# A change to a kernel

A Trainium2 kernel in raw Bass. Each change is traced through the code before it is run; then its result is given, and at the end why.

## The inputs

From the reference program:

~~~python
kernel_name = 'mk_seq_postln_d1_jaxref_r8_22b9d2'
_drawn_inputs = setup_inputs
def setup_inputs(seed: int=0):
    np.random.seed(seed)
    _w = jnp.asarray
    def _L0_attn_setup():
        import jax, jax.numpy as jnp
        import numpy as np
        B, S, E, H = (8, 128, 128, 16)
        EPS = 0.001
        key = jax.random.key(seed)
        ks = jax.random.split(key, 5)
        x = jax.random.normal(ks[0], (B, S, E), dtype=jnp.float32)
        Wq = jax.random.normal(ks[1], (E, E), dtype=jnp.float32) * 0.02
        Wk = jax.random.normal(ks[2], (E, E), dtype=jnp.float32) * 0.02
        Wv = jax.random.normal(ks[3], (E, E), dtype=jnp.float32) * 0.02
        rel_table = jax.random.normal(ks[4], (2 * S - 1, H), dtype=jnp.float32) * 0.02
        gamma = jnp.ones((E,), dtype=jnp.float32)
        beta = jnp.zeros((E,), dtype=jnp.float32)
        return {'x': x, 'Wq': Wq, 'Wk': Wk, 'Wv': Wv, 'rel_table': rel_table, 'gamma': gamma, 'beta': beta}
    _L0_attn_in = _L0_attn_setup()
    def _L0_ffn_setup():
        import jax, jax.numpy as jnp
        import numpy as np
        TOP_K = 4
        key = jax.random.key(seed)
        ks = jax.random.split(key, 5)
        B, T, D = (2, 128, 128)
        P, PD = (32, 32)
        return {'x': jax.random.normal(ks[0], (B, T, D), dtype=jnp.float32), 'hasher_w': jax.random.normal(ks[1], (PD, D), dtype=jnp.float32) * 0.03, 'keys': jax.random.normal(ks[2], (P, PD), dtype=jnp.float32) * 0.1, 'values_down': jax.random.normal(ks[3], (P, D, PD), dtype=jnp.float32) * 0.01, 'values_up': jax.random.normal(ks[4], (P, PD, D), dtype=jnp.float32) * 0.01, 'scale': jnp.full((1,), 0.1, dtype=jnp.float32)}
    _L0_ffn_in = _L0_ffn_setup()
    _d = {'L0_attn_x': _L0_attn_in['x'], 'L0_attn_Wq': _L0_attn_in['Wq'], 'L0_attn_Wk': _L0_attn_in['Wk'], 'L0_attn_Wv': _L0_attn_in['Wv'], 'L0_attn_rel_table': _L0_attn_in['rel_table'], 'L0_attn_gamma': _L0_attn_in['gamma'], 'L0_attn_beta': _L0_attn_in['beta'], 'L0_ffn_hasher_w': _L0_ffn_in['hasher_w'], 'L0_ffn_keys': _L0_ffn_in['keys'], 'L0_ffn_values_down': _L0_ffn_in['values_down'], 'L0_ffn_values_up': _L0_ffn_in['values_up'], 'L0_ffn_scale': _L0_ffn_in['scale']}
    _x0 = _d['L0_attn_x']
    _d['L0_attn_x'] = jax.random.normal(jax.random.fold_in(jax.random.key(seed), 1), (4, 512, 128), dtype=_x0.dtype)
    del _x0
    return _d
def setup_inputs(seed=0):
    import zlib
    import numpy as np
    out = dict(_drawn_inputs(seed))
    spreads = {'L0_attn_gamma': (1.0, 0.2), 'L0_attn_beta': (0.0, 0.1)}
    factors = {'L0_attn_Wq': 8.0,
     'L0_attn_Wk': 8.0,
     'L0_ffn_hasher_w': 42.005,
     'L0_ffn_keys': 41.407,
     'L0_ffn_values_down': 44.173,
     'L0_ffn_values_up': 40.714}
    for name, (base, spread) in spreads.items():
        noise = np.random.default_rng([zlib.crc32(name.encode()), seed]).standard_normal(out[name].shape)
        drawn = base * np.exp(spread * noise) if base else spread * noise
        out[name] = jnp.asarray(drawn.astype(out[name].dtype))
    for name, factor in factors.items():
        out[name] = (out[name] * factor).astype(out[name].dtype)
    return out
~~~

## The kernel

This version passes the check below. Parts that the changes do not touch are left out, as marked.

~~~python
import concourse.bass as bass
from concourse import mybir
from contextlib import ExitStack
def bass_postln_attention_product_key_ffn(nc, x, w_q, w_k, w_v, rel_table, gamma, beta,
                                          hasher_w, keys, values_down, values_up, ffn_scale, out):
    F32, BF16 = mybir.dt.float32, mybir.dt.bfloat16
    ALU, ACT, AX = mybir.AluOpType, mybir.ActivationFunctionType, mybir.AxisListType
    B, S, E = x.shape
    H = rel_table.shape[1]
    D = E // H
    P = 128
    C = S // P
    J = 4
    G = H // J
    U = G * C
    NE, PD = keys.shape
    NJ = P // PD
    FJ = NE // NJ
    PAIRS, HALF_TILE = G // 2, 16
    TOPK = 4
    PARTS = 3
    TERMS = PARTS * PARTS * D
    SHIFT_ROW = 96
    SCORE_SCALE = float(E) ** -0.5
# ... lines 25 to 30 left out
    EPS_ATTENTION, EPS_LN = 1e-3, 1e-5
# ... lines 32 to 38 left out
    with ctx:
# ... lines 40 to 43 left out
        def sem(name):
            return ctx.enter_context(nc.semaphore(name))
        ident, ident_bf = sb("ident", [P, P]), sb("ident_bf", [P, P], BF16)
        minus_half, zeros = sb("minus_half", [P, C]), sb("zeros", [P, NE])
        wq_sb, wk_sb, wv_sb = sb("wq_sb", [P, E]), sb("wk_sb", [P, E]), sb("wv_sb", [P, E])
        gamma_sb, beta_sb = sb("gamma_sb", [P, E]), sb("beta_sb", [P, E])
        hasher_sb, keys_sb, keys_t = sb("hasher_sb", [PD, E]), sb("keys_sb", [NE, PD]), sb("keys_t", [PD, NE])
        sim_w = sb("sim_w", [P, NE])
        down_sb = sb("down_sb", [P, NE, PD])
        up_sb = sb("up_sb", [P, FJ, E])
        scale_sb, half_scale = sb("scale_sb", [P, 1]), sb("half_scale", [P, 1])
        rel_win = sb("rel_win", [P, NWIN // P, P])
        rel_t = sb("rel_t", [P, NWIN])
        x_sb = sb("x_sb", [P, B, C, E])
# ... lines 58 to 67 left out
        probs = sb("probs", [P, 2, J, S])
        o_sb = sb("o_sb", [P, S])
        rsum = sb("rsum", [P, C, J, 2])
        attn = sb("attn", [P, C, E])
        bias_t = sb("bias_t", [P, 2, S])
        bias_v = sb("bias_v", [P, C, H, B, D])
        z = sb("z", [P, C, E])
        stats, mv = sb("stats", [P, C, 6]), sb("mv", [P, C, 2])
        late_stats, late_mv = sb("late_stats", [P, C, 6]), sb("late_mv", [P, C, 2])
        late_veps, late_rstd = sb("late_veps", [P, C]), sb("late_rstd", [P, C])
        veps, rstd = sb("veps", [P, C]), sb("rstd", [P, C])
        x1, x1_t = sb("x1", [P, C, E]), sb("x1_t", [P, S])
        sim, top = sb("sim", [P, C, NE]), sb("top", [P, C, 8])
        sdiff, sexp = sb("sdiff", [P, C, NE]), sb("sexp", [P, C, NE])
        above, ties, rank = sb("above", [P, C, NE]), sb("ties", [P, C, NE]), sb("rank", [P, C, NE])
        keep, mask, wexp = sb("keep", [P, C, NE]), sb("mask", [P, C, NE]), sb("wexp", [P, C, NE])
        n_above, wsum, winv, wscale = sb("n_above", [P, C]), sb("wsum", [P, C]), sb("winv", [P, C]), sb("wscale", [P, C])
        w_tok, w_res = sb("w_tok", [P, C, NE]), sb("w_res", [P, C, NE])
# ... lines 86 to 88 left out
        tanh_sb = sb("tanh_sb", [P, 3, S])
        hid = sb("hid", [P, FJ, S])
        y, y_out = sb("y", [P, C, E]), sb("y_out", [P, C, E])
        st_ps = pb("st_ps", [P, 3, S])
        sm_ps = pb("sm_ps", [P, 2, S])
        ov_ps = pb("ov_ps", [P, S])
        mi_ps = pb("mi_ps", [P, S])
        si_ps = pb("si_ps", [P, S])
        stack_dram = nc.dram_tensor("stack_dram", [B, 2, H, D * PARTS * PARTS, S], BF16, kind="Internal").ap()
# ... lines 98 to 114 left out
        scores_ready, probs_ready, pv_done = sem("scores_ready"), sem("probs_ready"), sem("pv_done")
        sm_ready, max_ready = sem("sm_ready"), sem("max_ready")
        shift_chain, shift_split = sem("shift_chain"), sem("shift_split")
        v_ready, o_copied, rsum_ready = sem("v_ready"), sem("o_copied"), sem("rsum_ready")
        xb_ready = sem("xb_ready")
        misc_ready, misc_done, hidden_made = sem("misc_ready"), sem("misc_done"), sem("hidden_made")
        side_ready, side_done = sem("side_ready"), sem("side_done")
        dve_step, pool_step, act_step = sem("dve_step"), sem("pool_step"), sem("act_step")
# ... lines 123 to 128 stand in the diff
            if t == 0 and u < C:
                return [divmod(k, C) for k in range(EARLY + u * (C + 1), EARLY + (u + 1) * (C + 1))]
            return [(u + LEAD, c) for c in range(C) if more or u + LEAD < U]
        JOBS = {0: (["up0", "up1"], ["o1"]), 1: (["up2", "up3"], []), 2: (["shift1", "up4"], ["up5"]),
                3: (["up6"], ["up7"]), 4: ([], []), 5: ([], ["x1t"]),
                6: (["shift2", "sim"], ["down0"]), 7: ([], ["down1"]), 8: ([], ["o0", "down2"]),
                9: (["shift3"], ["down3"]), 10: ([], ["wt", "down4"]), 11: (["w0"], ["down5", "w1"]),
# ... lines 136 to 141 stand in the diff
        def is_misc(n):
            return n[:2] != "up" and n not in SIDE
        def is_kept(n):
            return is_misc(n) and n[:4] != "down"
        def is_side(n):
            return n in SIDE
        FIRST, SECOND, EVERY, LAST_ONE, TAIL = ((True, False, True, False), (True, True, True, False), (True,) * 4,
                                                (True, True, False, True), (False, True, False, True))
        KINDS = [FIRST, SECOND] + [EVERY] * (B - 3) + [LAST_ONE, TAIL]
        def here(n, attention, experts, more, late):
            if n in SPREAD and not attention:
# ... lines 153 to 159 stand in the diff
            before = 0 if counted is is_side else 1
            before += sum(counted(n) for kind in KINDS[:t] for n in jobs_of(kind))
            if t == B + 1:
                return before + 1
            names = jobs_of(KINDS[t])
            return before + sum(counted(n) for n in names[:names.index(name) + 1])
        def shift_job(t, g, counted):
            if g:
# ... lines 168 to 181 stand in the diff
            return next(n for n in range(1, 5) if score_bank((k - n) % (U * J)) == score_bank(k))
        DVE_STEPS = ["astats", "amv", "bstats", "bmv", "top", "above", "ties", "n_above", "rank", "keep", "mask",
                     "wexp", "wsum", "winv", "wscale", "w"]
        LATE_STEPS = ["cstats", "cmv"]
        POOL_STEPS = ["bias", "aeps", "acentre", "apow", "ascale", "gamma", "resid", "beps", "bcentre", "bpow",
                      "bscale", "sdiff"]
        LATE_POOL = ["ceps", "ccentre", "cpow"]
        ACT_STEPS = ["tanh0", "tanh1", "sexp"] + [f"tanh{j}" for j in range(2, FJ)]
# ... lines 190 to 203 stand in the diff
            return [(st_ps[:, 0, :], st_ps[:, 2, :]), (st_ps[:, 1, :], st_ps[:, 0, :])][(g - CG) % 2]
        def split_count(b, a):
            return 2 * (b - 1) + a + 1
        def is0(t):
            return t == 0
# ... lines 209 to 216 stand in the diff
            def load_slice(t, g):
                if not is0(t):
                    sp.wait_ge(scores_ready, (t - 1) * (J * U) + J * C * (g + 1))
# ... lines 220 to 289 left out
            def store(f):
                sp.wait_ge(y_made, f + 1)
# ... lines 292 to 299 stand in the diff
                n, m = t * G + g, neg_max[:, g % 2, :]
                pool.wait_ge(max_ready, n * (J * C) + J * C)
                if not (is0(t) and g == 0):
                    pool.wait_ge(misc_ready, shift_job(t, g - 1, is_misc) if g else shift_job(t - 1, G - 1, is_misc))
# ... lines 304 to 319 left out
            def norm(f, k, eps, dst, src, centre=True):
                made, done = (late_step, late_pool) if k == "c" else (dve_step, pool_step)
                m, v, scale = (late_mv, late_veps, late_rstd) if k == "c" else (mv, veps, rstd)
                pool.wait_ge(made, dve_at(f, k + "mv"))
                apart(pool)
                nc.gpsimd.tensor_scalar(v[:], m[:, :, 1], eps, None, ALU.add).then_inc(done, 1)
                if centre:
                    nc.gpsimd.tensor_tensor(dst, src, m[:, :, 0:1].to_broadcast([P, C, E]), ALU.subtract) \
                        .then_inc(done, 1)
                pool.wait_ge(done, pool_at(f, k + "eps"))
                nc.gpsimd.tensor_tensor(scale[:], v[:], minus_half[:], ALU.pow).then_inc(done, 1)
                if centre:
                    pool.wait_ge(done, pool_at(f, k + "pow"))
                    return nc.gpsimd.tensor_tensor(dst, dst, scale[:].unsqueeze(2).to_broadcast([P, C, E]), ALU.mult)
            def weigh(f, t, j):
                pool.wait_ge(hidden_made, hidden_count(f, j))
                if t < B:
                    pool.wait_ge(side_done, job(t, f"w{j}", is_side))
                else:
                    pool.wait_ge(tail_copied, TAIL_POOL.index(j) + 1)
                nc.gpsimd.tensor_tensor(hid[:, j], hid[:, j], w_rows[:, j], ALU.mult).then_inc(weighed, 1)
            def split_weights(f):
                pool.wait_ge(dve_step, dve_at(f, "w"))
                if f:
                    pool.wait_ge(side_ready, job(f, "wt", is_side))
                    apart(pool)
                nc.gpsimd.tensor_copy(w_parts[:, :, 0, :], w_tok[:]).then_inc(w_chain, 1)
                pool.wait_ge(w_chain, f * 3 + 1)
                nc.gpsimd.tensor_sub(w_res[:], w_tok[:], w_parts[:, :, 0, :]).then_inc(w_chain, 1)
                pool.wait_ge(w_chain, f * 3 + 2)
                nc.gpsimd.tensor_copy(w_parts[:, :, 1, :], w_res[:]).then_inc(w_chain, 1)
                pool.wait_ge(w_chain, f * 3 + 3)
                nc.gpsimd.tensor_sub(w_parts[:, :, 2, :], w_res[:], w_parts[:, :, 1, :]).then_inc(w_split, 1)
# ... lines 353 to 399 left out
            def round_(t, attention, experts, more, late):
# ... lines 401 to 403 left out
                if experts and attention:
                    pool.wait_ge(misc_done, job(t, f"o{PAIRS - 1}", is_kept))
                    nc.gpsimd.tensor_tensor(z[:].rearrange("p c (h d) -> p c h d", d=D),
                                            attn[:].rearrange("p c (h d) -> p c h d", d=D),
# ... lines 408 to 418 stand in the diff
                                            ALU.mult).then_inc(pool_step, 1)
                    pool.wait_ge(pool_step, pool_at(f, "gamma"))
                    nc.gpsimd.tensor_tensor(z[:], z[:], x_sb[:, f], ALU.add).then_inc(pool_step, 1)
                    if late:
                        pool.wait_ge(side_done, job(t, f"up{FJ - 1}", is_side))
                    norm(f, "b", EPS_LN, x1[:], z[:]).then_inc(pool_step, 1)
# ... lines 425 to 430 left out
                if experts:
                    pool.wait_ge(dve_step, dve_at(f, "top"))
                    nc.gpsimd.tensor_tensor(sdiff[:], sim[:], top[:, :, 0:1].to_broadcast([P, C, NE]),
                                            ALU.subtract).then_inc(pool_step, 1)
                if attention:
                    if more:
                        fetch_values(t + 1, 1)
# ... lines 438 to 444 stand in the diff
                        fetch_values(t + 1, 2)
                        split_shift(t + 1, 0)
                    if experts:
                        for j in range(FJ // 2, FJ):
                            weigh(f, t, j)
            def late_norm(f):
# ... lines 451 to 457 stand in the diff
                return nc.scalar.activation(dst, src, ACT.Copy, scale=scale)
            def middle_parts(b):
                for a in range(2):
                    act.wait_ge(*((last_resid, a + 1) if b == B - 1 else (resid_made, 2 * b + a + 1)))
                    copy(parts[:, b, a, 1, :], resid[:, b % 2, a]).then_inc(mid_made if b else first_mid, 1)
# ... lines 463 to 534 left out
            def expert_copy(t, name):
# ... lines 536 to 547 left out
                elif name in SPREAD:
                    j = int(name[1:])
                    act.wait_ge(side_ready, job(t, name, is_side))
                    if t > 1:
                        act.wait_ge(weighed, hidden_count(f - 1, j))
                    copy(w_rows[:, j], si_ps[:]).then_inc(side_done, 1)
# ... lines 554 to 560 stand in the diff
                        if name.startswith("shift") and here(name, attention, experts, more, late):
                            shift_copy(*((t, int(name[5:])) if name != "shift0" else (t + 1, 0)))
# ... lines 563 to 565 left out
                for u in range(U):
                    before, behind = jobs_at((attention, experts, more, late), u)
# ... lines 568 to 575 left out
                    if u == 8 and experts:
                        act.wait_ge(pool_step, pool_at(t - 1, "sdiff"))
                        nc.scalar.activation(sexp[:], sdiff[:], ACT.Exp).then_inc(act_step, 1)
                    if attention:
# ... lines 580 to 588 stand in the diff
            def resids(b):
# ... lines 590 to 612 left out
            def attend(t, n, in_round):
                name = f"o{n}"
                if is_side(name):
                    dve.wait_ge(side_ready, job(in_round, name, is_side))
                else:
                    dve.wait_ge(misc_ready, job(in_round, name, is_misc))
                bank, done = (si_ps, side_done) if is_side(name) else (mi_ps, misc_done)
                o = bank[:].rearrange("p (c j k w) -> p c j k w", c=C, j=J, k=2)
                nc.vector.reciprocal(rsum[:], o[:, :, :, :, D]).then_inc(rsum_ready, 1)
                dve.wait_ge(rsum_ready, t * PAIRS + n + 1)
                for k in range(2):
                    g = 2 * n + k
                    i = nc.vector.tensor_tensor(attn[:, :, g * J * D:(g + 1) * J * D].rearrange("p c (j d) -> p c j d", d=D),
# ... lines 626 to 631 stand in the diff
                into, _, done = norm_buffers(k)
                for c in chunks:
                    i = nc.vector.bn_stats(into[:, c, :], src[:, c, :])
                if c == C - 1:
                    i.then_inc(done, 1)
            def mv_of(f, k):
                of, into, done = norm_buffers(k)
                dve.wait_ge(done, dve_at(f, k + "stats"))
                apart(dve)
                for c in range(C):
                    i = nc.vector.bn_aggr(into[:, c, :], of[:, c, :])
                i.then_inc(done, 1)
            def after(f, name):
                dve.wait_ge(dve_step, dve_at(f, name))
            def step(i):
                i.then_inc(dve_step, 1)
            def flat(a):
# ... lines 649 to 692 stand in the diff
                elif at == (2, 0):
                    stats_of(f, "a", z, SECOND_HALF)
                elif at == (2, 1):
                    mv_of(f, "a")
                elif at == ((3, 1) if late else (4, 2)):
                    dve.wait_ge(pool_step, pool_at(f, "resid"))
                    stats_of(f, "b", z, FIRST_HALF)
                elif at == ((3, 2) if late else (4, 3)):
# ... lines 701 to 707 stand in the diff
                        i = nc.vector.max(top[:, c, :], sim[:, c, :])
                    step(i)
                elif at == (7, 1):
                    after(f, "top")
                    fourth = top[:, :, TOPK - 1:TOPK].to_broadcast([P, C, NE])
# ... lines 713 to 743 left out
                elif at == (9, 3):
# ... lines 745 to 754 stand in the diff
                nc.vector.scalar_tensor_tensor(out=flat(y), in0=flat(x1), scalar=2.0, in1=si_ps[:],
                                               op0=ALU.mult, op1=ALU.add).then_inc(side_done, 1)
            def late_stats_of(f, in_round, chunks=range(C)):
                dve.wait_ge(side_done, job(in_round, f"up{FJ - 1}", is_side))
                stats_of(f, "c", y, chunks)
            def round_(t, attention, experts, more, late):
                for u in range(U):
                    maxima = maxima_of(t, u, more) if attention else []
                    for s in range(C):
                        for pos_c in maxima[s:s + 1] if s < C - 1 else maxima[s:]:
# ... lines 765 to 770 stand in the diff
                            elif (u, s) in ((4, 1), (4, 2)):
                                late_stats_of(t - 2, t, FIRST_HALF if s == 1 else SECOND_HALF)
                            elif (u, s) == (4, 3):
                                mv_of(t - 2, "c")
# ... lines 775 to 792 stand in the diff
        @block.tensor
        def _(pe):
# ... lines 795 to 841 left out
            def values(t, u):
                n, g, kc = t * U + u, u // C, u % C
                if kc == 0:
# ... lines 845 to 852 stand in the diff
                i.then_inc(pv_done, 1)
            def turn(dst, src, idn):
                return nc.tensor.transpose(dst, src, idn)
            def up(f, j, in_round):
                if j == 0:
# ... lines 858 to 873 stand in the diff
                    up(t - 2, int(name[2:]), t)
                    return
                bank, ready = (si_ps, side_ready) if is_side(name) else (mi_ps, misc_ready)
                if is_side(name):
# ... lines 878 to 894 stand in the diff
                    for c in range(C):
                        i = turn(bank[:, c * P:(c + 1) * P], o_sb[:, c * P:(c + 1) * P], ident[:])
                elif name.startswith("shift"):
                    g = int(name[5:])
# ... lines 899 to 909 stand in the diff
                    for c in range(C):
# ... lines 911 to 918 left out
                elif name in SPREAD:
                    pe.wait_ge(side_done, job(t, "wt", is_side))
                    i = spread_weights(bank[:, :], int(name[1:]))
                else:
# ... lines 923 to 929 stand in the diff
                return nc.tensor.matmul(bank, spread[:, j].rearrange("r n p -> r (n p)"), w_t[:], start=True, stop=True)
# ... lines 931 to 989 left out
            def round_(t, attention, experts, more, late):
                kind = (attention, experts, more, late)
                def jobs(half):
                    for name in half:
                        if here(name, *kind):
# ... lines 995 to 1002 stand in the diff
                            maximum_scores(t, *pos_c)
# ... lines 1004 to 1018 left out
                    score(3)
# ... lines 1020 to 1033 stand in the diff
    import numpy as np
    import concourse.bacc as bacc
# ... lines 1036 to 1042 left out
        args.append(nc.dram_tensor(name, a.shape, _mybir.dt.from_np(a.dtype), kind="ExternalInput").ap())
# ... lines 1044 to 1047 left out
~~~

## The check

Each version is built for the chip and then run in the instruction-level simulator with its race detector on. The run must end, and the outputs must be finite and agree with the reference within bounds. A version can fail by a data race, a semaphore race, a deadlock, NaN or inf, wrong values, a read of memory that it has not written, or a refusal by the build. The simulator fills memory that was never written with NaN and refuses most reads of bytes that still belong to an earlier tile.

## Change 1, to the kernel above

~~~diff
--- before.py
+++ after.py
@@ -123,6 +123,8 @@
         spread_made, w_split, w_chain = sem("spread_made"), sem("w_split"), sem("w_chain")
         tail_spread, tail_copied = sem("tail_spread"), sem("tail_copied")
         tail_made, late_step, late_pool = sem("tail_made"), sem("late_step"), sem("late_pool")
+        tail_down, tail_normed = sem("tail_down"), sem("tail_normed")
+        tail_up, tail_y, half_made = sem("tail_up"), sem("tail_y"), sem("half_made")
         weighed, tail_weighed = sem("weighed"), sem("tail_weighed")
         y_made, y_stored = sem("y_made"), sem("y_stored")
         def maxima_of(t, u, more):
@@ -136,6 +138,7 @@
                 12: (["w2"], ["down6", "w3"]), 13: (["w4"], ["down7", "w5"]), 14: (["shift0", "w6"], []),
                 15: ([], ["w7"])}
         SHORT_JOBS = {**JOBS, 5: ([], []), 6: (["x1t", "shift2"], ["sim", "down0"])}
+        TAIL_JOBS = {0: (["o1"], [f"up{j}" for j in range(FJ)]), 5: ([], ["x1t"]), 6: (["sim"], []), 11: ([], ["wt"])}
         OWN = ("shift0", "shift1", "shift2", "shift3", "o0")
         SPREAD = tuple(f"w{j}" for j in range(FJ))
         SIDE = ("x1t", "sim", "o0", "wt", f"up{FJ - 1}") + SPREAD
@@ -153,7 +156,7 @@
                 return False
             return (late if n[:2] == "up" else attention if n in OWN else experts) and (more or n != "shift0")
         def jobs_at(kind, u):
-            return (SHORT_JOBS if kind == SECOND else JOBS).get(u, ([], []))
+            return (SHORT_JOBS if kind == SECOND else TAIL_JOBS if kind == TAIL else JOBS).get(u, ([], []))
         def jobs_of(kind):
             return [n for u in range(U) for half in jobs_at(kind, u) for n in half if here(n, *kind)]
         def job(t, name, counted):
@@ -168,14 +171,20 @@
                 return job(t, f"shift{g}", counted)
             return 1 if is0(t) else job(t - 1, "shift0", counted)
         FIRST_HALF, SECOND_HALF = range(C // 2), range(C // 2, C)
-        TAIL_VECTOR = [j for j in range(FJ) if j % 3 != 2]
-        TAIL_POOL = [j for j in range(FJ) if j % 3 == 2]
+        TAIL_VECTOR, TAIL_POOL = [0, 1, 3, 4, 6, 7], [2, 5]
+        TAIL_DOWN = [0, 1, 2, 3, 7, 4, 5, 6]
+        CHUNKED = 3
         def hidden_count(f, j):
-            return f * FJ + (j + 1)
-        def down_bank(t, j):
-            return st_ps[:, j % 3, :] if t == B else mi_ps[:, :]
+            return f * FJ + (TAIL_DOWN.index(j) if f == B - 1 else j) + 1
+        def tail_down_bank(j):
+            return sm_ps[:, j // 4, :] if j % 4 == 3 else st_ps[:, j % 4, :]
+        def tail_tanh(j):
+            return probs[:, j // J, j % J, :]
+        def tail_y_bank(c, width=S // 2):
+            first = c % 2 * P
+            return (si_ps[:, first:first + width] if c < C // 2 else st_ps[:, 0, first:first + width])
         def tail_bank(j):
-            return [ov_ps[:, :], sm_ps[:, 0, :], sm_ps[:, 1, :], mi_ps[:, :]][j % 4]
+            return [ov_ps[:, :], mi_ps[:, :], sm_ps[:, 0, :], sm_ps[:, 1, :]][j % 4]
         def score_bank(k):
             return 1 if k == U * J - 1 else k % 3
         def scores_since(k):
@@ -190,14 +199,16 @@
         def dve_at(f, name):
             names = LATE_STEPS if name in LATE_STEPS else DVE_STEPS
             return f * len(names) + (names.index(name) + 1)
-        POOL_TAIL, LATE_POOL_TAIL = ["aeps", "apow", "beps", "bpow", "sdiff"], ["ceps", "cpow"]
+        POOL_TAIL, LATE_POOL_TAIL = ["aeps", "apow", "beps", "bpow"], ["ceps", "cpow"]
         def pool_at(f, name):
-            tail = f == B - 1
             if name in LATE_POOL:
-                return f * len(LATE_POOL) + ((LATE_POOL_TAIL if tail else LATE_POOL).index(name) + 1)
-            return f * len(POOL_STEPS) + ((POOL_TAIL if tail else POOL_STEPS).index(name) + 1)
+                if f < B - 2:
+                    return f * len(LATE_POOL) + (LATE_POOL.index(name) + 1)
+                return (B - 2) * len(LATE_POOL) + (f - (B - 2)) * len(LATE_POOL_TAIL) + (LATE_POOL_TAIL.index(name) + 1)
+            return f * len(POOL_STEPS) + ((POOL_TAIL if f == B - 1 else POOL_STEPS).index(name) + 1)
+        ACT_TAIL = ["tanh0", "sexp"] + [f"tanh{j}" for j in TAIL_DOWN[1:]]
         def act_at(f, name):
-            return f * len(ACT_STEPS) + (ACT_STEPS.index(name) + 1)
+            return f * len(ACT_STEPS) + ((ACT_TAIL if f == B - 1 else ACT_STEPS).index(name) + 1)
         def prep_banks(b):
             return [(st_ps[:, 0, :], st_ps[:, 1, :], st_ps[:, 2, :]), (ov_ps[:, :], mi_ps[:, :], si_ps[:, :])][b % 2]
         def bias_banks(g):
@@ -209,8 +220,10 @@
         def apart(engine):
             engine.sem_inc(waits_met, 1)
         def rounds(engine, round_):
-            for t, kind in enumerate(KINDS):
+            for t, kind in enumerate(KINDS[:-1]):
                 round_(t, *kind)
+        def half_of(rows, half):
+            return rows[half * (S // 2):(half + 1) * (S // 2)].rearrange("(c p) e -> p c e", p=P)
         block = ctx.enter_context(nc.Block())
         @block.sync
         def _(sp):
@@ -292,8 +305,11 @@
                 apart(sp)
                 sp.dma_start(out[f].rearrange("(c p) e -> p c e", p=P), y_out[:]).then_inc(y_stored, 16)
             rounds(sp, round_)
-            store(B - 1)
-            sp.wait_ge(y_stored, 16 * B + 1)
+            store(B - 2)
+            sp.wait_ge(y_made, B)
+            apart(sp)
+            sp.dma_start(half_of(out[B - 1], 0), y_out[:, 0:C // 2]).then_inc(y_stored, 16)
+            sp.wait_ge(y_stored, 16 * (B + 1) + 1)
         @block.gpsimd
         def _(pool):
             def split_shift(t, g):
@@ -408,11 +424,7 @@
                                             bias_v[:, :, :, f, :], ALU.add).then_inc(pool_step, 1)
                 if attention:
                     split_shift(t, 1)
-                if experts and not attention:
-                    norm(f, "a", EPS_ATTENTION, None, None, centre=False)
-                    norm(f, "b", EPS_LN, None, None, centre=False)
-                    late_norm(t - 2)
-                elif experts:
+                if experts:
                     norm(f, "a", EPS_ATTENTION, z[:], z[:]).then_inc(pool_step, 1)
                     pool.wait_ge(pool_step, pool_at(f, "ascale"))
                     nc.gpsimd.tensor_tensor(z[:], z[:], gamma_sb[:].unsqueeze(1).to_broadcast([P, C, E]),
@@ -438,7 +450,7 @@
                     split_shift(t, 3)
                 if experts:
                     split_weights(f)
-                    for j in range(FJ // 2) if attention else TAIL_POOL:
+                    for j in range(FJ // 2):
                         weigh(f, t, j)
                 if attention:
                     if more:
@@ -451,7 +463,20 @@
                 pool.wait_ge(y_stored, f * 16 + 1)
                 norm(f, "c", EPS_LN, y_out[:], y[:]).then_inc(y_made, 1)
             rounds(pool, round_)
-            norm(B - 1, "c", EPS_LN, None, None, centre=False)
+            f = B - 1
+            norm(f, "a", EPS_ATTENTION, None, None, centre=False)
+            norm(f, "b", EPS_LN, None, None, centre=False)
+            norm(f - 1, "c", EPS_LN, None, None, centre=False)
+            split_weights(f)
+            for j in TAIL_POOL:
+                weigh(f, B, j)
+            norm(f, "c", EPS_LN, None, None, centre=False)
+            pool.wait_ge(late_pool, pool_at(f, "cpow"))
+            pool.wait_ge(y_stored, f * 16 + 1)
+            for c in SECOND_HALF:
+                i = nc.gpsimd.tensor_scalar(y_out[:, c, :], y[:, c, :], late_mv[:, c, 0:1], late_rstd[:, c:c + 1],
+                                            ALU.subtract, ALU.mult)
+            i.then_inc(half_made, 1)
         @block.scalar
         def _(act):
             def copy(dst, src, scale=1.0):
@@ -554,7 +579,7 @@
                 else:
                     act.wait_ge(misc_ready, job(t, name, is_misc))
                     j = int(name[4:])
-                    nc.scalar.activation(tanh_sb[:, j % 3, :], down_bank(t, j), ACT.Tanh, scale=0.5).then_inc(act_step, 1)
+                    nc.scalar.activation(tanh_sb[:, j % 3, :], mi_ps[:], ACT.Tanh, scale=0.5).then_inc(act_step, 1)
             def round_(t, attention, experts, more, late):
                 def copies(half):
                     for name in half:
@@ -580,9 +605,30 @@
                         exp(t, u, J - 1)
                     copies(behind)
             rounds(act, round_)
+            def tail_gate(j):
+                act.wait_ge(tail_down, TAIL_DOWN.index(j) + 1)
+                nc.scalar.activation(tail_tanh(j), tail_down_bank(j), ACT.Tanh, scale=0.5).then_inc(act_step, 1)
+            act.wait_ge(pv_done, B * U)
+            act.wait_ge(side_ready, job(B - 1, "o0", is_side))
+            copy(o_sb[:], ov_ps[:]).then_inc(o_copied, 1)
+            expert_copy(B, "x1t")
+            tail_gate(0)
+            act.wait_ge(side_done, job(B, "sim", is_side))
+            nc.scalar.activation(sexp[:], sdiff[:], ACT.Exp).then_inc(act_step, 1)
+            tail_gate(1)
+            tail_gate(2)
+            tail_gate(3)
+            tail_gate(7)
+            tail_gate(4)
+            tail_gate(5)
+            expert_copy(B, "wt")
+            tail_gate(6)
             for n, j in enumerate(TAIL_POOL):
                 act.wait_ge(tail_spread, j + 1)
                 copy(w_rows[:, j], tail_bank(j)).then_inc(tail_copied, 1)
+            act.wait_ge(half_made, 1)
+            apart(act)
+            nc.scalar.dma_start(half_of(out[B - 1], 1), y_out[:, C // 2:]).then_inc(y_stored, 16)
         @block.vector
         def _(dve):
             nc.vector.memset(q_stack[64:P].bitcast(F32), 0.0).then_inc(rows_cleared, 1)
@@ -626,6 +672,13 @@
                                                 o[:, :, :, k, 0:D], rsum[:, :, :, k].unsqueeze(3).to_broadcast([P, C, J, D]),
                                                 ALU.mult)
                 i.then_inc(done, 1)
+            def add_bias(f, part):
+                heads = slice(part.start // D, part.stop // D)
+                dve.wait_ge(side_done if part.start == 0 else misc_done,
+                            job(f, "o0", is_side) if part.start == 0 else job(f + 1, f"o{PAIRS - 1}", is_kept))
+                nc.vector.tensor_tensor(z[:, :, part].rearrange("p c (h d) -> p c h d", d=D),
+                                        attn[:, :, part].rearrange("p c (h d) -> p c h d", d=D),
+                                        bias_v[:, :, heads, f, :], ALU.add).then_inc(tail_made, 1)
             def norm_buffers(k):
                 return (late_stats, late_mv, late_step) if k == "c" else (stats, mv, dve_step)
             def stats_of(f, k, src, chunks=range(C)):
@@ -649,44 +702,13 @@
                 return a[:].rearrange("p c n -> p (c n)")
             def hidden(t, j):
                 dve.wait_ge(act_step, act_at(t - 1, f"tanh{j}"))
-                nc.vector.scalar_tensor_tensor(out=hid[:, j], in0=tanh_sb[:, j % 3, :], scalar=1.0, in1=down_bank(t, j),
+                nc.vector.scalar_tensor_tensor(out=hid[:, j], in0=tanh_sb[:, j % 3, :], scalar=1.0, in1=mi_ps[:],
                                                op0=ALU.add, op1=ALU.mult).then_inc(hidden_made, 1)
-            def tail_norms(f):
-                def normed(k, dst, n):
-                    dve.wait_ge(pool_step, pool_at(f, k + "pow"))
-                    for c in range(C):
-                        i = nc.vector.tensor_scalar(dst[:, c, :], z[:, c, :], mv[:, c, 0:1], rstd[:, c:c + 1],
-                                                    ALU.subtract, ALU.mult)
-                    i.then_inc(tail_made, 1)
-                    dve.wait_ge(tail_made, n)
-                dve.wait_ge(misc_done, job(f + 1, f"o{PAIRS - 1}", is_kept))
-                nc.vector.tensor_tensor(z[:].rearrange("p c (h d) -> p c h d", d=D),
-                                        attn[:].rearrange("p c (h d) -> p c h d", d=D),
-                                        bias_v[:, :, :, f, :], ALU.add).then_inc(tail_made, 1)
-                dve.wait_ge(tail_made, 1)
-                stats_of(f, "a", z)
-                mv_of(f, "a")
-                normed("a", z, 2)
-                nc.vector.tensor_tensor(z[:], z[:], gamma_sb[:].unsqueeze(1).to_broadcast([P, C, E]),
-                                        ALU.mult).then_inc(tail_made, 1)
-                dve.wait_ge(tail_made, 3)
-                nc.vector.tensor_tensor(z[:], z[:], x_sb[:, f], ALU.add).then_inc(tail_made, 1)
-                dve.wait_ge(tail_made, 4)
-                stats_of(f, "b", z)
-                mv_of(f, "b")
-                late_y(f - 1, B)
-                late_stats_of(f - 1, B)
-                normed("b", x1, 5)
-                mv_of(f - 1, "c")
             def expert_steps(t, u, s, attention, late):
                 f = t - 1
                 at = (u, s)
                 if at == (1, 0):
                     attend(f, PAIRS - 1, t)
-                    if not attention:
-                        tail_norms(f)
-                elif at < (5, 0) and not attention:
-                    return
                 elif at == (1, 3):
                     dve.wait_ge(pool_step, pool_at(f, "bias"))
                     stats_of(f, "a", z, FIRST_HALF)
@@ -701,7 +723,7 @@
                     stats_of(f, "b", z, SECOND_HALF)
                 elif at == ((3, 3) if late else (5, 0)):
                     mv_of(f, "b")
-                elif at == ((7, 0) if attention and not late else (6, 3)):
+                elif at == ((6, 3) if late else (7, 0)):
                     dve.wait_ge(side_done, job(t, "sim", is_side))
                     apart(dve)
                     for c in range(C):
@@ -745,10 +767,7 @@
                     after(f, "wscale")
                     step(nc.vector.tensor_tensor(w_tok[:], wexp[:], wscale[:].unsqueeze(2).to_broadcast([P, C, NE]),
                                                  ALU.mult))
-                    if not attention:
-                        for j in range(3):
-                            hidden(t, j)
-                if s == 0 and 7 <= u < 7 + FJ and (attention or u >= 10):
+                if s == 0 and 7 <= u < 7 + FJ:
                     hidden(t, u - 7)
             def late_y(f, in_round):
                 dve.wait_ge(side_ready, job(in_round, f"up{FJ - 1}", is_side))
@@ -765,6 +784,8 @@
                             maximum(t, *pos_c)
                         if attention and (u, s) == (10, 1):
                             attend(t, 0, t)
+                            if not more:
+                                add_bias(t, slice(0, E // 2))
                         if late and attention:
                             if (u, s) == (4, 0):
                                 late_y(t - 2, t)
@@ -775,18 +796,112 @@
                         if experts:
                             expert_steps(t, u, s, attention, late)
             rounds(dve, round_)
-            f = B - 1
-            for j in TAIL_VECTOR:
-                dve.wait_ge(hidden_made, hidden_count(f, j))
+            def weigh(j):
+                dve.wait_ge(hidden_made, hidden_count(B - 1, j))
                 dve.wait_ge(tail_spread, j + 1)
                 nc.vector.tensor_tensor(hid[:, j], hid[:, j], tail_bank(j), ALU.mult).then_inc(tail_weighed, 1)
+            def tail_hidden(j):
+                dve.wait_ge(act_step, act_at(B - 1, f"tanh{j}"))
+                nc.vector.scalar_tensor_tensor(out=hid[:, j], in0=tail_tanh(j), scalar=1.0, in1=tail_down_bank(j),
+                                               op0=ALU.add, op1=ALU.mult).then_inc(hidden_made, 1)
+            f = B - 1
+            attend(f, PAIRS - 1, B)
+            add_bias(f, slice(E // 2, E))
+            dve.wait_ge(tail_made, 2)
+            stats_of(f, "a", z)
+            mv_of(f, "a")
+            dve.wait_ge(dve_step, dve_at(f, "amv"))
+            for c in range(C):
+                i = nc.vector.scalar_tensor_tensor(out=z[:, c, :], in0=z[:, c, :], scalar=mv[:, c, 0:1], in1=gamma_sb[:],
+                                                   op0=ALU.subtract, op1=ALU.mult)
+            i.then_inc(tail_made, 1)
+            dve.wait_ge(tail_made, 3)
+            dve.wait_ge(pool_step, pool_at(f, "apow"))
+            for c in range(C):
+                i = nc.vector.scalar_tensor_tensor(out=z[:, c, :], in0=z[:, c, :], scalar=rstd[:, c:c + 1],
+                                                   in1=x_sb[:, f, c, :], op0=ALU.mult, op1=ALU.add)
+            i.then_inc(tail_made, 1)
+            dve.wait_ge(tail_made, 4)
+            stats_of(f, "b", z)
+            mv_of(f, "b")
+            late_y(f - 1, B)
+            late_stats_of(f - 1, B)
+            dve.wait_ge(pool_step, pool_at(f, "bpow"))
+            for c in range(C):
+                nc.vector.tensor_scalar(x1[:, c, :], z[:, c, :], mv[:, c, 0:1], rstd[:, c:c + 1],
+                                        ALU.subtract, ALU.mult).then_inc(tail_normed, 1)
+            mv_of(f - 1, "c")
+            dve.wait_ge(side_ready, job(B, "sim", is_side))
+            found = si_ps[:, 0:C * NE].rearrange("p (c n) -> p c n", c=C)
+            for c in range(C):
+                i = nc.vector.max(top[:, c, :], found[:, c, :])
+            step(i)
+            after(f, "top")
+            fourth = top[:, :, TOPK - 1:TOPK].to_broadcast([P, C, NE])
+            step(nc.vector.tensor_tensor(above[:], found, fourth, ALU.is_gt))
+            step(nc.vector.tensor_tensor(ties[:], found, fourth, ALU.is_equal))
+            nc.vector.tensor_tensor(sdiff[:], found, top[:, :, 0:1].to_broadcast([P, C, NE]), ALU.subtract)                 .then_inc(side_done, 1)
+            after(f, "above")
+            step(nc.vector.tensor_reduce(n_above[:], above[:], AX.X, ALU.add))
+            after(f, "n_above")
+            for c in range(C):
+                i = nc.vector.tensor_tensor_scan(rank[:, c, :], ties[:, c, :], zeros[:], n_above[:, c:c + 1],
+                                                 ALU.add, ALU.add)
+            step(i)
+            after(f, "rank")
+            step(nc.vector.scalar_tensor_tensor(out=flat(keep), in0=flat(rank), scalar=float(TOPK),
+                                                in1=flat(ties), op0=ALU.is_le, op1=ALU.mult))
+            after(f, "keep")
+            step(nc.vector.tensor_tensor(mask[:], keep[:], above[:], ALU.add))
+            after(f, "mask")
+            dve.wait_ge(act_step, act_at(f, "sexp"))
+            step(nc.vector.tensor_tensor(wexp[:], sexp[:], mask[:], ALU.mult))
+            after(f, "wexp")
+            step(nc.vector.tensor_reduce(wsum[:], wexp[:], AX.X, ALU.add))
+            after(f, "wsum")
+            step(nc.vector.reciprocal(winv[:], wsum[:]))
+            after(f, "winv")
+            step(nc.vector.tensor_scalar(wscale[:], winv[:], half_scale[:, 0:1], None, ALU.mult))
+            after(f, "wscale")
+            step(nc.vector.tensor_tensor(w_tok[:], wexp[:], wscale[:].unsqueeze(2).to_broadcast([P, C, NE]), ALU.mult))
+            tail_hidden(0)
+            tail_hidden(1)
+            tail_hidden(2)
+            tail_hidden(3)
+            tail_hidden(7)
+            tail_hidden(4)
+            weigh(0)
+            tail_hidden(5)
+            weigh(1)
+            tail_hidden(6)
+            weigh(3)
+            weigh(4)
+            weigh(6)
+            weigh(7)
+            dve.wait_ge(late_pool, pool_at(f - 1, "cpow"))
+            dve.wait_ge(y_stored, (f - 1) * 16 + 1)
+            for c in range(C):
+                i = nc.vector.tensor_scalar(y_out[:, c, :], y[:, c, :], late_mv[:, c, 0:1], late_rstd[:, c:c + 1],
+                                            ALU.subtract, ALU.mult)
+            i.then_inc(y_made, 1)
             dve.wait_ge(y_made, B - 1)
-            late_y(f, B + 1)
-            late_stats_of(f, B + 1)
-            mv_of(f, "c")
+            for half, chunks in enumerate((FIRST_HALF, SECOND_HALF)):
+                dve.wait_ge(tail_up, half + 1)
+                part = slice(half * (C // 2), (half + 1) * (C // 2))
+                nc.vector.scalar_tensor_tensor(out=y[:, part].rearrange("p c e -> p (c e)"),
+                                               in0=x1[:, part].rearrange("p c e -> p (c e)"), scalar=2.0,
+                                               in1=tail_y_bank(part.start), op0=ALU.mult, op1=ALU.add).then_inc(tail_y, 1)
+                dve.wait_ge(tail_y, 2 * half + 1)
+                for c in chunks:
+                    i = nc.vector.bn_stats(late_stats[:, c, :], y[:, c, :])
+                i.then_inc(tail_y, 1)
+                dve.wait_ge(tail_y, 2 * half + 2)
+                for c in chunks:
+                    i = nc.vector.bn_aggr(late_mv[:, c, :], late_stats[:, c, :])
+            i.then_inc(late_step, 2)
             dve.wait_ge(late_pool, pool_at(f, "cpow"))
             dve.wait_ge(y_stored, f * 16 + 1)
-            for c in range(C):
+            for c in FIRST_HALF:
                 i = nc.vector.tensor_scalar(y_out[:, c, :], y[:, c, :], late_mv[:, c, 0:1], late_rstd[:, c:c + 1],
                                             ALU.subtract, ALU.mult)
             i.then_inc(y_made, 1)
@@ -845,8 +960,12 @@
                     pe.wait_ge(v_ready, t * G + g + 1)
                     if g % 2 == 0 and not (is0(t) and g == 0):
                         pe.wait_ge(o_copied, t * PAIRS + g // 2)
-                pe.wait_ge(probs_ready, J * n + J)
+                last = n == B * U - 1
+                if not last:
+                    pe.wait_ge(probs_ready, J * n + J)
                 for j in range(J):
+                    if last:
+                        pe.wait_ge(probs_ready, J * n + j + 1)
                     i = nc.tensor.matmul(ov_ps[j * TILE:(j + 1) * TILE, :], v_cur[:, kc, g * J + j, :],
                                          probs[:, u % 2, j, :], start=(g % 2 == 0 and kc == 0),
                                          stop=(g % 2 == 1 and kc == C - 1))
@@ -858,16 +977,24 @@
                     count = job(in_round, f"up{FJ - 1}", is_side) - 1
                     if count > 0:
                         pe.wait_ge(side_done, count)
-                if f == B - 1:
-                    pe.wait_ge(*((tail_weighed, TAIL_VECTOR.index(j) + 1) if j in TAIL_VECTOR else
-                                 (weighed, f * FJ + TAIL_POOL.index(j) + 1)))
-                else:
-                    pe.wait_ge(weighed, hidden_count(f, j))
+                pe.wait_ge(weighed, hidden_count(f, j))
                 for c in range(C):
                     i = nc.tensor.matmul(si_ps[:, c * P:(c + 1) * P], hid[:, j, c * P:(c + 1) * P], up_sb[:, j, :],
                                          start=(j == 0 and c == 0), stop=(j == FJ - 1), skip_group_check=True)
                 if j == FJ - 1:
                     i.then_inc(side_ready, 1)
+            def tail_up_part(j, c):
+                return nc.tensor.matmul(tail_y_bank(c, P), hid[:, j, c * P:(c + 1) * P], up_sb[:, j, :],
+                                        start=(j == 0 and c % 2 == 0), stop=(j == FJ - 1), skip_group_check=True)
+            def tail_up_ready(j):
+                if j in TAIL_VECTOR:
+                    pe.wait_ge(tail_weighed, TAIL_VECTOR.index(j) + 1)
+                else:
+                    pe.wait_ge(weighed, (B - 1) * FJ + TAIL_POOL.index(j) + 1)
+            def tail_product(j):
+                tail_up_ready(j)
+                for c in range(C):
+                    tail_up_part(j, c)
             def misc(t, name, kind):
                 f = t - 1
                 if name.startswith("up"):
@@ -878,17 +1005,13 @@
                     count = job(t, name, is_side) - 1
                     if count > 0:
                         pe.wait_ge(side_done, count)
-                elif not (name.startswith("down") and down_bank(t, 0) is not mi_ps and t == B):
+                else:
                     count = job(t, name, is_kept)
                     pe.wait_ge(misc_done, count - 1 if is_kept(name) else count)
                     names = [n for n in jobs_of(kind) if is_misc(n)]
                     last = names[names.index(name) - 1] if names[0] != name else name
                     if last != name and last.startswith("down"):
                         pe.wait_ge(hidden_made, hidden_count(f, int(last[4:])))
-                    elif last == name and t == B:
-                        pe.wait_ge(hidden_made, hidden_count(f - 1, FJ - 1))
-                elif int(name[4:]) >= 3:
-                    pe.wait_ge(hidden_made, hidden_count(f, int(name[4:]) - 3))
                 if name.startswith("o"):
                     n = int(name[1:])
                     pe.wait_ge(o_copied, (f if n == PAIRS - 1 else t) * PAIRS + n + 1)
@@ -899,11 +1022,11 @@
                     pe.wait_ge(shift_split, (t + 1 if g == 0 else t) * G + g + 1)
                     i = turn(mi_bf[:, 0:P], shift_parts[:].rearrange("p i n -> p (i n)"), ident_bf[:])
                 elif name == "x1t":
-                    if kind[0]:
+                    if t < B:
                         pe.wait_ge(pool_step, pool_at(f, "bscale"))
-                    else:
-                        pe.wait_ge(tail_made, 5)
                     for c in range(C):
+                        if t == B:
+                            pe.wait_ge(tail_normed, c + 1)
                         i = turn(bank[:, c * P:(c + 1) * P], x1[:, c, :], ident[:])
                 elif name == "sim":
                     pe.wait_ge(side_done, job(t, "x1t", is_side))
@@ -923,7 +1046,7 @@
                     j = int(name[4:])
                     if j == 0:
                         pe.wait_ge(experts_loaded, 32)
-                    i = nc.tensor.matmul(down_bank(t, j), down_sb[:, j * NJ:(j + 1) * NJ, :], x1_t[:],
+                    i = nc.tensor.matmul(mi_ps[:], down_sb[:, j * NJ:(j + 1) * NJ, :], x1_t[:],
                                          start=True, stop=True)
                 i.then_inc(ready, 1)
             def spread_weights(bank, j):
@@ -995,8 +1118,6 @@
                             misc(t, name, kind)
                 for u in range(U):
                     before, behind = jobs_at(kind, u)
-                    if not attention and u == 0:
-                        before, behind = behind, before
                     todo = maxima_of(t, u, more) if attention else []
                     def maxima(k):
                         for pos_c in todo[k:k + 1] if k < C - 1 else todo[k:]:
@@ -1020,14 +1141,58 @@
                     maxima(3)
                     jobs(behind)
             rounds(pe, round_)
+            def tail_spreading(j):
+                spread_weights(tail_bank(j), j).then_inc(tail_spread, 1)
+            def tail_first_layer(j):
+                nc.tensor.matmul(tail_down_bank(j), down_sb[:, j * NJ:(j + 1) * NJ, :], x1_t[:],
+                                 start=True, stop=True).then_inc(tail_down, 1)
+            f = B - 1
+            values(f, U - 1)
+            pe.wait_ge(hidden_made, hidden_count(f - 1, FJ - 1))
+            pe.wait_ge(o_copied, B * PAIRS)
+            for c in range(C):
+                i = turn(mi_ps[:, c * P:(c + 1) * P], o_sb[:, c * P:(c + 1) * P], ident[:])
+            i.then_inc(misc_ready, 1)
+            for j in range(FJ):
+                up(f - 1, j, B)
+            misc(B, "x1t", TAIL)
+            misc(B, "sim", TAIL)
+            tail_first_layer(0)
+            tail_first_layer(1)
+            tail_first_layer(2)
+            tail_first_layer(3)
+            tail_first_layer(7)
+            pe.wait_ge(hidden_made, hidden_count(f, 0))
+            tail_first_layer(4)
+            pe.wait_ge(hidden_made, hidden_count(f, 1))
+            tail_first_layer(5)
+            misc(B, "wt", TAIL)
+            pe.wait_ge(hidden_made, hidden_count(f, 2))
+            tail_first_layer(6)
             pe.wait_ge(side_done, job(B, "wt", is_side))
-            for j in range(FJ):
-                if j >= 4:
-                    pe.wait_ge(*((tail_weighed, TAIL_VECTOR.index(j - 4) + 1) if j - 4 in TAIL_VECTOR else
-                                 (tail_copied, TAIL_POOL.index(j - 4) + 1)))
-                spread_weights(tail_bank(j), j).then_inc(tail_spread, 1)
-            for j in range(FJ):
-                up(B - 1, j, B + 1)
+            tail_spreading(0)
+            tail_spreading(1)
+            pe.wait_ge(hidden_made, hidden_count(f, 3))
+            tail_spreading(2)
+            pe.wait_ge(hidden_made, hidden_count(f, 7))
+            tail_spreading(3)
+            tail_product(0)
+            tail_spreading(4)
+            tail_product(1)
+            tail_spreading(5)
+            tail_product(2)
+            pe.wait_ge(tail_copied, 1)
+            tail_spreading(6)
+            tail_product(3)
+            tail_spreading(7)
+            tail_product(4)
+            for j in range(FJ - CHUNKED, FJ):
+                tail_up_ready(j)
+            for chunks in (FIRST_HALF, SECOND_HALF):
+                for j in range(FJ - CHUNKED, FJ):
+                    for c in chunks:
+                        i = tail_up_part(j, c)
+                i.then_inc(tail_up, 1)
 _INS = ["L0_attn_x", "L0_attn_Wq", "L0_attn_Wk", "L0_attn_Wv", "L0_attn_rel_table", "L0_attn_gamma", "L0_attn_beta",
         "L0_ffn_hasher_w", "L0_ffn_keys", "L0_ffn_values_down", "L0_ffn_values_up", "L0_ffn_scale"]
 def kernel(**inputs):
~~~

### Trace

1. Hunks in order.
 - Five new semaphores: `tail_down`, `tail_normed`, `tail_up`, `tail_y`, `half_made`.
 - `TAIL_JOBS`, chosen by `jobs_at` for TAIL.
 - `TAIL_VECTOR`, `TAIL_POOL`, `TAIL_DOWN`, `hidden_count`, and bank maps over `st_ps`, `sm_ps`, `si_ps`, `ov_ps`, `mi_ps`, `probs`.
 - `POOL_TAIL`, `pool_at`, `ACT_TAIL`, `act_at`.
 - `rounds` drops TAIL; `half_of`.
 - SP: two half stores replace the last one.
 - Pool, Scalar, Vector and Tensor: the tail is written out by hand.
 - Vector, round 3: `add_bias` writes half of `z` early.
 - `values` waits per `j` on its last call.

2. Constants: B=4, C=4, J=4, U=16, FJ=8, PAIRS=2. KINDS has five entries and the rounds run t=0..3. `jobs_of(TAIL)` is o1, up0..up7, x1t, sim, wt. The side jobs are up7, x1t, sim, wt, at base+1..base+4. Their `side_done` increments come from Vector (`late_y`), Scalar (x1t copy), Vector (the `sdiff` instruction) and Scalar (wt copy). PE waits on the preceding one before each, so the count is serial. The only misc job is o1, matched by one `misc_ready` increment.

3. Step counts. Pool ends round 3 at 3*12=36; aeps, apow, beps, bpow give 37..40, which `pool_at` returns. `late_pool`: f=0,1 give 6, f=2 gives 7,8 and f=3 gives 9,10, matching. `act_step`: base 27, order tanh0, sexp, tanh1,2,3,7,4,5,6; Scalar issues exactly that, with the wt copy between 5 and 6. `hidden_made`: 24 plus the `TAIL_DOWN` index plus 1; Vector calls `tail_hidden` in 0,1,2,3,7,4,5,6. `dve_step` keeps 16 names in the same order.

4. `i.then_inc(late_step, 2)`: after f=2 `late_step` is 6, so this makes 8 = `dve_at(3,"cmv")`. The Trainium skill's overview says compute semaphores increment by 1. Is 2 refused? No printed builder line settles it; the count is consistent, and it remains a small build risk.

5. Does the early `add_bias(t, slice(0, E // 2))` at (10,1) of round 3 overwrite `z` while f=2 still uses it? The last reader is Pool's bcentre into `x1`. Vector passed (6,3), `side_done` for sim, which follows PE's sim, the x1t copy, PE's x1t and `pool_at(f,"bscale")`, hence bcentre. `z` is free. `attn[:, :, 0:64]` is g=0,1, written by `attend(t, 0, t)`, and the wait on o0's `side_done` covers it. The other half follows o1's `misc_done`; then `dve.wait_ge(tail_made, 2)`. The writer of `bias_v` is left out, but Pool reads it from round 1 on.

6. Last values: n=63, waits 253..256 on `probs_ready`, one increment per `j` as `J * n + J` implies. The body of `exp` is left out; order 0..3 with `exp(t, u, J - 1)` last is consistent. All scores are therefore read before `st_ps` is reused. Scalar waits `pv_done` >= 64 before writing tanh into `probs`, so no value matmul is still reading it.

7. PE o1: `hidden_made` >= 24 frees `mi_ps` from down7, and `o_copied` >= 8 needs Scalar's copy after `pv_done` and o0's `side_ready`. up0 waits on w7's `side_done`. Vector's `late_y(f - 1, B)` then reads `x1` of f=2, and Vector waits for its `side_done` in `late_stats_of(f - 1, B)` before later instructions write the new `x1`. `tail_normed` is raised per chunk, and PE waits c+1 before each transpose.

8. Norm a: (z-mean)*gamma, `tail_made` 3, then *rstd + x with apow waited. This equals the old ascale, gamma, resid chain. `mv` is rewritten by bmv only after `tail_made` 4; Pool's aeps read precedes apow, which Vector awaited. `rstd` is rewritten by bpow only after bmv, which follows its reading. Each `scalar_tensor_tensor` has its operands in SBUF and a [P,1] scalar.

9. `found` is `si_ps[:, 0:128]` read by max, above, ties and sdiff: each has one PSUM input, as the PSUM page allows. PE's wt overwrites `si_ps` only after `side_done` of sim, raised by the last of the four reads on Vector's strict FIFO. Is the old sim copy scaled? That line is left out; a scale cannot be excluded, but nothing printed shows one.

10. Down banks: 0,1,2 in `st_ps` 0,1,2; 3 and 7 in `sm_ps` 0 and 1; then 4,5,6 in `st_ps` again after `hidden_made` 25, 26, 27. Each hidden follows its tanh, so both readers are finished. `sm_ps` from the maxima is read by Vector well before `late_y`. Different engines never share a bank here without a wait.

11. Spread banks: 0 `ov_ps` (copied out, `o_copied`), 1 `mi_ps` (o1 consumed), 2 `sm_ps` 0 after hidden 3 (count 28), 3 `sm_ps` 1 after hidden 7 (29). 4 reuses `ov_ps` after `tail_product(0)` waits `tail_weighed` 1; 5 reuses `mi_ps` after product 1; 6 waits `tail_copied` 1; 7 reuses `sm_ps` 1 after product 3, `tail_weighed` 3. All closed.

12. Up product: `tail_y_bank` puts c=0,1 in `si_ps` and c=2,3 in `st_ps` 0. Does the shared bank lose a partial sum? `start` is set at j=0 for c=0 and c=2 only. By the PSUM page that clears the bank's bits and c=1, c=3 then overwrite, so there is one clear per bank. Is `st_ps` 0 free? Down4's reader `tail_hidden(4)` precedes `weigh(0)` on Vector, and PE waited on `tail_weighed`. The wt data in `si_ps` is freed by `side_done` wt.

13. Chunked end: j=5,6,7 on chunks 0,1, `tail_up` 1, then chunks 2,3, `tail_up` 2. Vector reads `si_ps` while PE writes `st_ps` 0: different banks. `tail_y` waits 1,2,3,4 order y, stats and aggr.

14. Cycle search. Vector's w_tok needs sexp; Scalar needs only gate 0 and sdiff. Hidden 0..3 and 7 need first layers issued without a hidden wait. Hidden 4 needs first layer 4, after hidden 0. `weigh(0)` needs spreading 0, after wt: Pool's split (after norm c of f=2, fed by Vector's `mv_of` before max) and Scalar's wt copy after gate 5, whose first layer is seventh, matching `TAIL_DOWN.index(5)+1`=7. hidden 6 comes after `weigh(0)`, and PE needs it for nothing earlier. Product 2 waits `weighed` 25: Pool needs `tail_copied` 1, Scalar needs `tail_spread` 3, already issued. No cycle.

15. Output. y_out for f=2 is written by Vector after `y_stored` >= 33, `y_made` 3; SP stores it, giving 49. Vector's first half and Pool's second half both wait 49. Can a half store supply another engine's 49? Each half store follows a wait that already saw 49, so no. The total is 5*16+1 = 81 = `16 * (B + 1) + 1`, and SP's last wait needs both. `late_mv` and `late_stats` are rewritten only after `y_made` B-1, behind f=2's readers on Vector, and after Vector's wait for f=2's cpow, which follows Pool's read of `late_mv`. Pool's `y` reads follow `late_step` 8.

16. `apart` is missing before the new max and the new `bn_aggr`, which had it before. It only increments `waits_met`; no printed line waits on that, and the new instructions still follow their data waits.

17. Forecast: every count, bank and reuse traced closes. The riskiest new access is the early half write of `z` in round 3, closed by `dve.wait_ge(side_done, job(t, "sim", is_side))`. What remains is the increment by 2 and lines left out. A pass is expected.

Verdict before the run: it passes the check (chance of passing: 83 in 100).

### Result

The version passed the check. It also gave the right result on a Trainium2 chip.

## Why change 1 passed

A near version failed with a data race:

~~~text
PsumBankConflict: PSUM bank conflict (core 0): DVE READ(si_ps) and the earlier PE WRITE(si_ps) both use PSUM bank 7, partitions 0-31, and nothing orders them: the earlier instruction is PE instruction #1146 and engine DVE is only synchronized with PE instructions through #1137.
Prior Instruction I-4602 :  PE Matmult out=[dt.float32@si_ps_set+384:[[512, 128], [1, 128]]] in=[dt.float32@up_sb_set+896:[[1024, 128], [1, 128]], dt.float32@hid_set+3968:[[4096, 128], [1, 128]]] start_tensor_calc=False stop_tensor_calc=True tile_size=(128, 128) tile_position=(0, 0)  update:S[tail_up]++1
[cut]
~~~

From that version to this one (the hunks that bear on the fault; one other is left out):

~~~diff
--- before.py
+++ after.py
@@ -181,4 +181,7 @@
         def tail_tanh(j):
             return probs[:, j // J, j % J, :]
+        def tail_y_bank(c, width=S // 2):
+            first = c % 2 * P
+            return (si_ps[:, first:first + width] if c < C // 2 else st_ps[:, 0, first:first + width])
         def tail_bank(j):
             return [ov_ps[:, :], mi_ps[:, :], sm_ps[:, 0, :], sm_ps[:, 1, :]][j % 4]
@@ -883,13 +886,17 @@
             i.then_inc(y_made, 1)
             dve.wait_ge(y_made, B - 1)
-            for c in range(C):
-                dve.wait_ge(tail_up, c + 1)
-                nc.vector.scalar_tensor_tensor(out=y[:, c, :], in0=x1[:, c, :], scalar=2.0,
-                                               in1=si_ps[:, c * P:(c + 1) * P], op0=ALU.mult, op1=ALU.add).then_inc(tail_y, 1)
-                dve.wait_ge(tail_y, 2 * c + 1)
-                i = nc.vector.bn_stats(late_stats[:, c, :], y[:, c, :])
+            for half, chunks in enumerate((FIRST_HALF, SECOND_HALF)):
+                dve.wait_ge(tail_up, half + 1)
+                part = slice(half * (C // 2), (half + 1) * (C // 2))
+                nc.vector.scalar_tensor_tensor(out=y[:, part].rearrange("p c e -> p (c e)"),
+                                               in0=x1[:, part].rearrange("p c e -> p (c e)"), scalar=2.0,
+                                               in1=tail_y_bank(part.start), op0=ALU.mult, op1=ALU.add).then_inc(tail_y, 1)
+                dve.wait_ge(tail_y, 2 * half + 1)
+                for c in chunks:
+                    i = nc.vector.bn_stats(late_stats[:, c, :], y[:, c, :])
                 i.then_inc(tail_y, 1)
-                dve.wait_ge(tail_y, 2 * c + 2)
-                i = nc.vector.bn_aggr(late_mv[:, c, :], late_stats[:, c, :])
+                dve.wait_ge(tail_y, 2 * half + 2)
+                for c in chunks:
+                    i = nc.vector.bn_aggr(late_mv[:, c, :], late_stats[:, c, :])
             i.then_inc(late_step, 2)
             dve.wait_ge(late_pool, pool_at(f, "cpow"))
@@ -976,7 +980,11 @@
                 pe.wait_ge(weighed, hidden_count(f, j))
                 for c in range(C):
-                    i = up_part(f, j, c)
+                    i = nc.tensor.matmul(si_ps[:, c * P:(c + 1) * P], hid[:, j, c * P:(c + 1) * P], up_sb[:, j, :],
+                                         start=(j == 0 and c == 0), stop=(j == FJ - 1), skip_group_check=True)
                 if j == FJ - 1:
                     i.then_inc(side_ready, 1)
+            def tail_up_part(j, c):
+                return nc.tensor.matmul(tail_y_bank(c, P), hid[:, j, c * P:(c + 1) * P], up_sb[:, j, :],
+                                        start=(j == 0 and c % 2 == 0), stop=(j == FJ - 1), skip_group_check=True)
             def tail_up_ready(j):
                 if j in TAIL_VECTOR:
@@ -987,5 +995,5 @@
                 tail_up_ready(j)
                 for c in range(C):
-                    up_part(B - 1, j, c)
+                    tail_up_part(j, c)
             def misc(t, name, kind):
                 f = t - 1
@@ -1181,7 +1189,8 @@
             for j in range(FJ - CHUNKED, FJ):
                 tail_up_ready(j)
-            for c in range(C):
+            for chunks in (FIRST_HALF, SECOND_HALF):
                 for j in range(FJ - CHUNKED, FJ):
-                    i = up_part(f, j, c)
+                    for c in chunks:
+                        i = tail_up_part(j, c)
                 i.then_inc(tail_up, 1)
 _INS = ["L0_attn_x", "L0_attn_Wq", "L0_attn_Wk", "L0_attn_Wv", "L0_attn_rel_table", "L0_attn_gamma", "L0_attn_beta",
~~~

The easiest place to break is the overlap at the end: Vector starts on the first half while PE still accumulates the second.

In the near version all four chunks lay in `si_ps`, and PE raised `tail_up` after every three matmuls. DVE was synchronized through #1137. The prior write #1146 stands nine matmuls later: `si_ps_set+384` and `hid_set+3968` are chunk 3 of j=7. So the colliding DVE read is likely that of chunk 0, after `dve.wait_ge(tail_up, c + 1)` with c=0. The two use different columns of one bank, but the message and the PSUM page of the Trainium skill judge by bank and partitions, not by column.

Here `tail_y_bank` puts chunks 0 and 1 in `si_ps` and chunks 2 and 3 in `st_ps[:, 0]`. PE finishes chunks 0 and 1 for j=5, 6, 7 before `tail_up` is 1; afterwards it writes only `st_ps`. Vector reads `st_ps` after `tail_up` is 2, when no PE write remains.

The split also keeps the sums: `start=(j == 0 and c % 2 == 0)` clears each bank once, before its second chunk is written. `st_ps[:, 0]` is free by then, since `tail_hidden(4)` precedes `weigh(0)` on Vector and PE waits on `tail_weighed`.

The trace in hindsight. The forecast was right. Step 13 decided it: Vector reads `si_ps` while PE writes `st_ps` 0, exactly the separation that the near version lacked. Step 12 closed the reuse of `st_ps` 0 and the single clear per bank. Step 1 misplaces one store: SP issues only the first half store of the last output, and Scalar issues the second with `nc.scalar.dma_start`; step 15 counts both correctly. The closing step ranked the early half write of `z` as riskiest; the near run points at the bank split instead. The passing run settles for the build and simulator the doubt in step 4 about `then_inc(late_step, 2)`, the possible scale of the sim copy in step 9 and the absent `apart` calls in step 16; the separate chip run also gave the right result. Steps 5, 6 and 9 leaned on left-out lines: the writer of `bias_v`, the body of `exp` and the old sim copy.

To carry over. When a PSUM result is handed over in parts so that Vector can start while PE still writes the rest, check that the remaining matmuls write another bank, or at least another 32-partition quadrant; disjoint columns of one bank and quadrant are not enough. When the interleaved chunks of such a sum are split over two banks, all on the same partitions, and `start` does the clearing, check too that each bank gets one `start`, before any of its other chunks.
